# A change to a kernel

A Trainium2 kernel in raw Bass. Each change is traced through the code before it is run; then its result is given, and at the end why.

## The inputs

From the reference program:

~~~python
kernel_name = 'mk_hybrid_d2_jaxref_r8_ea5b22'
~~~

The reference program's inputs, by name, type and shape:

~~~text
L0_attn_a_hidden_states: float32 [2, 1024, 128]
L0_attn_a_attention_mask: float32 [4, 128]
L0_attn_a_rel_embeddings: float32 [64, 128]
L0_attn_a_Wq: float32 [128, 128]
L0_attn_a_bq: float32 [128]
L0_attn_a_Wk: float32 [128, 128]
L0_attn_a_bk: float32 [128]
L0_attn_a_Wv: float32 [128, 128]
L0_attn_a_bv: float32 [128]
L0_attn_a_Wo: float32 [128, 128]
L0_attn_a_bo: float32 [128]
L0_attn_a_ln_scale: float32 [128]
L0_attn_a_ln_bias: float32 [128]
L0_attn_b_Wz: float32 [128, 128]
L0_attn_b_bz: float32 [128]
L0_attn_b_Wx: float32 [128, 128]
L0_attn_b_bx: float32 [128]
L0_attn_b_WB: float32 [128, 16]
L0_attn_b_bB: float32 [16]
L0_attn_b_WC: float32 [128, 16]
L0_attn_b_bC: float32 [16]
L0_attn_b_Wdt: float32 [128, 128]
L0_attn_b_bdt: float32 [128]
L0_attn_b_A_log: float32 [128, 16]
L0_attn_b_Wout: float32 [128, 128]
L0_attn_b_bout: float32 [128]
L0_ffn_wqkv: float32 [2, 128, 1536]
L0_ffn_q_scale: float32 [2, 64]
L0_ffn_k_scale: float32 [2, 64]
L0_ffn_wo: float32 [2, 512, 128]
L0_ffn_ln_g: float32 [2, 128]
L0_ffn_ln_b: float32 [2, 128]
L0_ffn_w1: float32 [2, 128, 682]
L0_ffn_b1: float32 [2, 682]
L0_ffn_w2: float32 [2, 341, 128]
L0_ffn_b2: float32 [2, 128]
L1_attn_a_Wq: float32 [128, 256]
L1_attn_a_Wk: float32 [128, 256]
L1_attn_a_Wv: float32 [128, 256]
L1_attn_a_Wo: float32 [256, 128]
L1_attn_a_lambda_q1: float32 [16, 8]
L1_attn_a_lambda_k1: float32 [16, 8]
L1_attn_a_lambda_q2: float32 [16, 8]
L1_attn_a_lambda_k2: float32 [16, 8]
L1_attn_a_rms_scale: float32 [16]
L1_attn_b_w_qkv: float32 [6, 128, 384]
L1_attn_b_w_out: float32 [6, 128, 128]
L1_attn_b_b_out: float32 [6, 128]
L1_attn_b_gamma: float32 [6, 128]
L1_attn_b_beta: float32 [6, 128]
L1_ffn_w_gate: int32 [384, 128]
L1_ffn_w_up: int32 [384, 128]
L1_ffn_w_down: int32 [128, 384]
~~~

## The kernel

This version passes the check below. Parts that the changes do not touch are left out, as marked.

~~~python
import math
from contextlib import ExitStack, contextmanager
import numpy as np
import concourse.bass as bass
from concourse import mybir
F32 = mybir.dt.float32
BF16 = mybir.dt.bfloat16
I32 = mybir.dt.int32
ALU = mybir.AluOpType
ACT = mybir.ActivationFunctionType
AX = mybir.AxisListType
P = 128
D = 128
TOK = 2048
NT = TOK // P
NCH = TOK // 512
class Stage:
    def __init__(self, nc, tag):
        self.nc, self.tag, self.stack, self.sems = nc, tag, ExitStack(), []
    def sb(self, name, shape, dt=F32):
        return self.stack.enter_context(self.nc.sbuf_tensor(f"{self.tag}_{name}", shape, dt))
    def ps(self, name, shape, dt=F32):
        return self.stack.enter_context(self.nc.psum_tensor(f"{self.tag}_{name}", shape, dt))
    def sem(self, name):
        s = self.nc.alloc_semaphore(name=f"{self.tag}_{name}")
        self.sems.append(s)
        return s
# ... lines 28 to 31 left out
    st = Stage(nc, tag)
# ... lines 33 to 37 left out
class Norm:
    def __init__(self, st, x, out, eps, tag=""):
# ... lines 40 to 46 left out
    def apply(self, eng, t, normed):
        eng.tensor_scalar(self.out[:, t, :], self.x[:, t, :], self.mean[:, t:t + 1], self.rstd[:, t:t + 1],
                          ALU.subtract, ALU.mult).then_inc(normed, 1)
    def vector(self, dve):
# ... lines 51 to 58 left out
        dve.tensor_scalar(mean[:], mean[:], 0.5, None, ALU.mult).then_inc(moments, 1)
        dve.tensor_tensor(diff[:], diff[:], diff[:], ALU.mult).then_inc(moments, 1)
        dve.tensor_scalar(ssq[:], ssq[:], 1.0 / D, self.eps, ALU.mult, ALU.add).then_inc(moments, 1)
        dve.wait_ge(moments, 6)
        dve.scalar_tensor_tensor(ssq[:], diff[:], 0.25, ssq[:], ALU.mult, ALU.add).then_inc(moments, 1)
# ... lines 64 to 79 left out
def layer_norm(nc, st, x, out, eps, tag=""):
# ... lines 81 to 91 left out
def norm_and_turn(nc, st, x, xn, xT, eps, ident, pt, load, affine=None, affine_loaded=None):
    norm = Norm(st, x, xn, eps)
    turned, kept = st.sem("nt_turned"), st.sem("nt_kept")
    with nc.Block() as block:
# ... lines 96 to 114 left out
        def _(act):
# ... lines 116 to 118 left out
            for c in range(NCH):
                act.wait_ge(turned, c + 1)
                dst = xT[:, c * 512:(c + 1) * 512]
                if affine is None:
                    act.activation(dst, pt[:, c % 2, :], ACT.Copy).then_inc(kept, 1)
                else:
                    act.activation(dst, pt[:, c % 2, :], ACT.Identity, bias=affine[:, 1:2],
                                   scale=affine[:, 0:1]).then_inc(kept, 1)
HEADS = 16
HD = D // HEADS
SEQ = 1024
BATCH = TOK // SEQ
QT = SEQ // P
# ... lines 132 to 181 left out
def attn_a_prepare(nc, x, d, cst, xn, vh, qh, kh, kf, tab, win, inv_scale):
    ident = cst["ident"]
    with stage(nc, "ap") as st:
# ... lines 185 to 200 left out
        far = st.sb("far", [2 * HEADS, 2, TOK])
# ... lines 202 to 221 left out
        def load(sp):
# ... lines 223 to 226 left out
            sp.dma_start(bkrow[:], d["L0_attn_a_bk"].rearrange("(o n) -> o n", o=1).to_broadcast([P, D])).then_inc(loaded, 16)
            sp.dma_start(bvrow[:], d["L0_attn_a_bv"].rearrange("(o n) -> o n", o=1).to_broadcast([P, D])).then_inc(loaded, 16)
# ... lines 229 to 233 left out
        with nc.Block() as block:
            @block.sync
            def _(sp):
                n = 0
                sp.wait_ge(filled, 3)
                for slot in range(2):
                    for side in range(2):
                        flat = win[slot, side].rearrange("t (p c) -> p t c", p=P)
# ... lines 242 to 252 left out
                for side, order in ((0, K_PARTS), (1, Q_PARTS)):
                    for r, part in enumerate(order):
                        for b in range(BATCH):
                            dst = tab[b * HEADS:(b + 1) * HEADS, r * HD:(r + 1) * HD, side * (P + 1):(side + 1) * (P + 1)]
                            sp.dma_start(dst, tparts[:, side, part, :]).then_inc(stored, 16)
# ... lines 258 to 280 left out
            def _(pe):
# ... lines 282 to 284 left out
                for side in range(2):
                    mm = pe.matmul(banks[:, 1 + side, 0:P + 3], posk[:], sel[:, side, :], start=True, stop=True)
# ... lines 287 to 310 left out
            def _(dve):
# ... lines 312 to 315 left out
                dve.tensor_scalar(table[:, 1, :], banks[:, 2, 0:P + 3], inv_scale, None, ALU.mult).then_inc(table_ready, 1)
                dve.wait_ge(table_ready, 2)
                for i in range(4):
                    dve.tensor_scalar(far_w[:, i // 2, i % 2, :], head_of[:], table[:, i // 2, P + 1 + i % 2:P + 2 + i % 2], None,
                                      ALU.mult).then_inc(farw_ready, 1)
# ... lines 321 to 327 left out
                for c in range(NCH):
                    cs = slice(c * 512, (c + 1) * 512)
                    dve.wait_ge(copied, 2 * c + 1)
                    dve.tensor_scalar(val[:, 0, cs], banks[:, 3, :], bq[:, 0:1], inv_scale, ALU.add, ALU.mult).then_inc(evac, 1)
# ... lines 332 to 336 left out
                for c in range(NCH):
                    dve.wait_ge(v_mm, c + 1)
                    b, k0 = 4 * c // QT, 4 * c % QT
                    dst = vh[:, k0:k0 + 4, b * HEADS:(b + 1) * HEADS, :].rearrange("p t g e -> p t (g e)")
                    src = banks[:, 5, :].rearrange("p (t n) -> p t n", t=4)
                    bv = bvrow[:].rearrange("p (o n) -> p o n", o=1).to_broadcast([P, 4, D])
                    dve.tensor_tensor(dst, src, bv, ALU.add).then_inc(v_ready, 1)
# ... lines 344 to 346 left out
                for c in range(NCH):
                    for i in range(2):
                        dve.wait_ge(far_mm, 2 * c + i + 1)
                        dve.tensor_copy(far[:, i, c * 512:(c + 1) * 512], banks[0:2 * HEADS, 6 + i, :]).then_inc(far_ready, 1)
                dve.wait_ge(fhigh, 1)
                dve.tensor_tensor(far_rest[:], far[:], far_parts[:, :, 0, :], ALU.subtract).then_inc(step, 1)
# ... lines 353 to 355 left out
            def _(act):
                act.wait_ge(evac, 8)
                for i in range(2):
                    act.activation(parts[:, i, 0, :], val[:, i, :], ACT.Copy).then_inc(high_done, 1)
                for i in range(2):
                    act.wait_ge(step, i + 1)
                    act.activation(parts[:, i, 1, :], rest[:, i, :], ACT.Copy).then_inc(mid_done, 1)
                act.wait_ge(far_ready, 2 * NCH)
                act.activation(far_parts[:, :, 0, :], far[:], ACT.Copy).then_inc(fhigh, 1)
                act.wait_ge(step, 3)
                act.activation(far_parts[:, :, 1, :], far_rest[:], ACT.Copy).then_inc(fmid, 1)
# ... lines 367 to 374 left out
def since(eng, sem, value):
    if not isinstance(value, int) or value > 0:
        eng.wait_ge(sem, value)
def attn_a_heads(nc, cst, ctx, vh, qh, kh, kf, tab, win):
    ident = cst["ident"]
    G = BATCH * HEADS
    NSTEP = 2 * QT
    PAIRS = QT // 2
    with stage(nc, "ah") as st:
        q_s = st.sb("q", [KROWS, 2, SEQ], BF16)
        kp_s = st.sb("kp", [KROWS, 2, SEQ], BF16)
# ... lines 386 to 391 stand in the diff
        probT = st.sb("probT", [P, 2, QT, P])
        v_s = st.sb("v", [P, 2, QT, VCOLS])
        outT = st.sb("outT", [P, 2, P])
        gather = st.sb("gather", [P, HD])
        negmax = st.sb("negmax", [P, 2])
        rowsum = st.sb("rowsum", [P, 2, QT])
        rinv = st.sb("rinv", [P, 2, QT])
        masks = st.sb("masks", [P, 2, P])
        scores = st.ps("scores", [P, 2, 2, 512])
        turned = st.ps("turned", [P, QT, P])
        BW = 2 * (P + 1)
        shared = st.ps("shared", [P, 2, 512])
        outp = shared[:, 0, BW:BW + P]
        ctxp = shared[:, 1, BW:BW + QT * HD].rearrange("p (t e) -> p t e", t=QT)
        mask_loaded = st.sem("mask_loaded")
# ... lines 407 to 413 stand in the diff
        v_clear, v_placed = st.sem("v_clear"), st.sem("v_placed")
        pv_done, out_kept, gathered = st.sem("pv_done"), st.sem("out_kept"), st.sem("gathered")
        rinv_ready, ctx_kept = st.sem("rinv_ready"), st.sem("ctx_kept")
        def passes(eng, run):
            run(0, True, False)
            with eng.Fori(1, G // 2 - 1) as i:
                run(i, False, False)
            run(G // 2 - 1, False, True)
        with nc.Block() as block:
            @block.sync
            def _(sp):
                def load_head(g, par):
                    sp.dma_start(q_s[:, par, :], qh[g]).then_inc(ops_loaded[par], 16)
                    for side, k_s in enumerate((kp_s, km_s)):
                        sp.dma_start(k_s[0:STACK, par, :], kh[g]).then_inc(ops_loaded[par], 16)
                        sp.dma_start(k_s[STACK:KROWS, par, :], kf[side, g]).then_inc(ops_loaded[par], 16)
                    sp.dma_start(tb_s[:, par, :], tab[g]).then_inc(ops_loaded[par], 16)
# ... lines 431 to 437 stand in the diff
                        sp.wait_ge(win_stored, 64 * g + 32 * (half + 1))
                        for side, buf in ((1, pwin), (0, cwin)):
                            src = win[par, side][:, 0:2 * P * P].rearrange("t (p c) -> p t c", p=P)
                            sp.dma_start(buf[:, par, tiles, :], src[:, tiles, :]).then_inc(win_loaded[par][half], 16)
                def run(i, first, last):
                    for par in range(1 if last else 2):
                        g1 = 2 * i + par + 1
                        since(sp, window_added, QT * (g1 - 1))
                        load_head(g1, 1 - par)
                        window_trip(g1, 1 - par)
                sp.dma_start(masks[:, 0, :], cst["mask_c"]).then_inc(mask_loaded, 16)
                sp.dma_start(masks[:, 1, :], cst["mask_p"]).then_inc(mask_loaded, 16)
                sp.dma_start(gather[:], cst["gather8"]).then_inc(mask_loaded, 16)
# ... lines 451 to 454 left out
            def _(pe):
                def band_tiles(pair, par):
                    for k in range(2):
                        ts = slice((2 * pair + k) * P, (2 * pair + k + 1) * P)
                        pe.matmul(shared[:, k, 0:P + 1], q_s[0:STACK, par, ts], tb_s[:, par, 0:P + 1], start=True,
                                  stop=True)
                        mm = pe.matmul(shared[:, k, P + 1:BW], kp_s[0:STACK, par, ts], tb_s[:, par, P + 1:BW],
                                       start=True, stop=True)
                    mm.then_inc(band_mm, 1)
# ... lines 464 to 487 left out
                def turn(n, s):
                    pe.wait_ge(probs_ready, n + 1)
                    since(pe, kept_a, n)
                    since(pe, kept_v, n)
# ... lines 492 to 494 left out
                def times_v(n, s, g):
# ... lines 496 to 499 left out
                    since(pe, out_kept, n)
# ... lines 501 to 505 left out
                def add_parts(n, s, g):
                    pe.wait_ge(out_kept, n + 1)
                    if s % QT == 0:
                        since(pe, ctx_kept, g)
                    pe.matmul(ctxp[:, s % QT, :], outT[:, s % 2, :], gather[:], start=True,
                              stop=True).then_inc(gathered, 1)
                def run(i, first, last):
                    for s in range(NSTEP):
                        n, par, t = NSTEP * i + s, s // QT, s % QT
                        more = not (last and par == 1)
                        if t in (0, PAIRS - 1):
                            pe.wait_ge(win_loaded[par][t // (PAIRS - 1)], 32 * (i + 1))
                        if not (first and s < 2):
# ... lines 519 to 525 stand in the diff
                            add_parts(*back(i, s, 3, NSTEP))
                        if not (first and s < 1):
                            turn(n - 1, s - 1)
                        if more and t < PAIRS:
                            if t == 0:
                                pe.wait_ge(ops_loaded[1 - par], 96 * (i + 1 + par))
                            if not (first and s < 2):
                                pe.wait_ge(out_kept, n - 1)
                            if t == 2:
                                since(pe, ctx_kept, 2 * i + par)
                            band_tiles(t, 1 - par)
# ... lines 537 to 545 stand in the diff
                turn(QT * G - 1, NSTEP - 1)
                add_parts(*back(G // 2, 0, 2, NSTEP))
                times_v(*back(G // 2, 0, 1, NSTEP))
# ... lines 549 to 562 stand in the diff
                    dve.tensor_copy(outT[:, s % 2, :], outp).then_inc(out_kept, 1)
                def keep_ctx(g, par):
                    dve.wait_ge(probs_ready, QT * (g + 1))
                    dve.reciprocal(rinv[:, par, :], rowsum[:, par, :]).then_inc(rinv_ready, 1)
                    dve.wait_ge(rinv_ready, g + 1)
                    dve.wait_ge(gathered, QT * (g + 1))
                    over = rinv[:, par, :].rearrange("p (t e) -> p t e", e=1).to_broadcast([P, QT, HD])
                    dve.tensor_tensor(ctx[:, :, g, :], ctxp[:], over, ALU.mult).then_inc(ctx_kept, 1)
                def keep_turned(n, s):
                    dve.wait_ge(probs_turned, n + 1)
                    since(dve, pv_done, n - 1)
                    dve.tensor_copy(probT[:, s % 2, QT // 2:QT, :], turned[:, QT // 2:QT, :]).then_inc(kept_v, 1)
                def run(i, first, last):
                    for s in range(NSTEP):
                        n, par, t = NSTEP * i + s, s // QT, s % QT
                        if t % PAIRS == 0:
                            dve.wait_ge(win_loaded[par][t // PAIRS], 32 * (i + 1))
# ... lines 580 to 583 left out
                        dve.tensor_tensor(row[:, lo:hi], row[:, lo:hi], cwin[:, par, t, off:off + hi - lo],
                                          ALU.add).then_inc(window_added, 1)
                        dve.wait_ge(window_added, n + 1)
                        dve.tensor_reduce(negmax[:, s % 2:s % 2 + 1], row, AX.X, ALU.max, negate=True).then_inc(max_ready, 1)
                        if not (first and s < 2):
                            keep_out(n - 2, s)
                        if t == 2 and not (first and par == 0):
# ... lines 591 to 603 stand in the diff
                keep_turned(n - 1, NSTEP - 1)
                keep_out(n - 1, NSTEP - 1)
                keep_ctx(G - 1, 1)
            @block.scalar
            def _(act):
                def keep_turned(n, s):
# ... lines 610 to 620 stand in the diff
                        if s % QT == 0 and not first:
                            act.wait_ge(rinv_ready, 2 * i + s // QT - 1)
# ... lines 623 to 628 stand in the diff
            def _(pool):
# ... lines 630 to 637 stand in the diff
    with stage(nc, "af") as st:
        wo = st.sb("wo", [D, D])
        rows = st.sb("rows", [P, 3, D])
        ctxT = st.sb("ctxT", [D, 2, P])
        y = st.sb("y", [P, NT, D])
        z = st.sb("z", [P, NT, D])
        banks = st.ps("banks", [P, 4, 512])
# ... lines 645 to 648 left out
        with nc.Block() as block:
            @block.sync
            def _(sp):
                sp.dma_start(wo[:], d["L0_attn_a_Wo"]).then_inc(loaded, 16)
                for i, name in enumerate(("bo", "ln_scale", "ln_bias")):
                    src = d["L0_attn_a_" + name].rearrange("(o n) -> o n", o=1).to_broadcast([P, D])
# ... lines 655 to 670 left out
            def _(act):
                for t in range(NT):
# ... lines 673 to 675 left out
                    act.activation(ctxT[:, t % 2, :], banks[:, t % 2, 0:P], ACT.Copy).then_inc(kept, 1)
# ... lines 677 to 686 left out
        with nc.Block() as block:
            @block.vector
            def _(dve):
                for t in range(NT):
                    dve.tensor_tensor(z[:, t, :], z[:, t, :], rows[:, 1, :], ALU.mult).then_inc(scaled, 1)
# ... lines 692 to 699 left out
FF_HD = 64
# ... lines 701 to 705 left out
NEG = -1e30
def ffn_constants():
    f4 = np.float32
    half = np.arange(0, FF_HD, 2, dtype=f4)
    inv_freq = (f4(1.0) / np.power(f4(10000.0), half / f4(FF_HD))).astype(f4)
    t = np.arange(SEQ, dtype=f4)
    freqs = t[:, None] * inv_freq[None, :]
    base = ((half + f4(0.4 * FF_HD)) / f4(1.4 * FF_HD)).astype(f4)
# ... lines 714 to 723 left out
    mask = np.where(np.stack([allowed, first], axis=1), 0.0, NEG).astype(f4)
# ... lines 725 to 727 left out
    return {"rot": np.ascontiguousarray(rot), "local_mask": mask, "shift": shift}
# ... lines 729 to 740 left out
def row_of(ap, n):
    return ap.rearrange("(o n) -> o n", o=1).to_broadcast([n, ap.shape[0]])
# ... lines 743 to 752 left out
def ffn_qkv(nc, u, d, cst, layer, tag, qT, kT, v_own, v_prev):
    ident = cst["ident"]
    QK = (2, FF_HEADS, FF_HD)
    with stage(nc, tag) as st:
# ... lines 757 to 775 left out
        with nc.Block() as block:
            @block.sync
            def _(sp):
                sp.dma_start(w[:], d["L0_ffn_wqkv"][layer]).then_inc(loaded, 16)
                sp.dma_start(srow[:, 0, :], d["L0_ffn_q_scale"][bass.ts(layer, 1), :].to_broadcast([P, FF_HD])).then_inc(loaded, 16)
                sp.dma_start(srow[:, 1, :], d["L0_ffn_k_scale"][bass.ts(layer, 1), :].to_broadcast([P, FF_HD])).then_inc(loaded, 16)
# ... lines 782 to 791 left out
            def _(pe):
                def turn_h(c):
                    since(pe, h_kept, 2 * c)
# ... lines 795 to 797 left out
                def turn(t):
                    pe.wait_ge(k_scaled, t + 1)
                    pe.wait_ge(q_scaled, t + 1)
                    since(pe, kept, 2 * t)
# ... lines 802 to 809 left out
                for t in range(NT):
# ... lines 811 to 813 left out
                    since(pe, products, 3 * (t - 1))
                    since(pe, squared, t - 1)
# ... lines 816 to 818 left out
                    since(pe, v_kept, t)
# ... lines 820 to 827 left out
            def _(act):
                def keep(t):
                    act.wait_ge(turned, t + 1)
                    for i, (buf, pad) in enumerate(((qT, 0), (kT, FF_WIN))):
                        src = tp[:, i, :].rearrange("p (c n) -> p c n", c=FF_PAIRS)
                        act.activation(buf[:, :, pad + t * P:pad + (t + 1) * P], src, ACT.Copy).then_inc(kept, 1)
                def keep_h(c):
                    act.wait_ge(h_turned, c + 1)
                    act.activation(hT[0:64, c * 512:(c + 1) * 512], hp[0:64, :], ACT.Copy).then_inc(h_kept, 1)
                    n = 512 if (c + 1) * 512 % SEQ else 511
                    act.activation(hT[64:P, c * 512 + 1:c * 512 + 1 + n], hp[64:P, 0:n], ACT.Copy).then_inc(h_kept, 1)
                act.wait_ge(filled, 4)
                keep_h(0)
                for t in range(NT + 3):
                    if t < NT:
                        act.wait_ge(qk_done, t + 1)
                        since(act, summed, t - 1)
# ... lines 845 to 848 left out
                    if t < NT:
                        act.wait_ge(v_done, t + 1)
                        act.activation(v_own[:, t, :, 0:FF_HD], vp[:].rearrange("p (h e) -> p h e", h=FF_HEADS),
                                       ACT.Copy).then_inc(v_kept, 1)
# ... lines 853 to 857 left out
            def _(dve):
                dve.wait_ge(loaded, 64)
                half = FF_HD // 2
                for i in range(2):
                    cosrow = srow[:, i, :].rearrange("p (o e) -> p o e", o=1).to_broadcast([P, QT, FF_HD])
                    dve.tensor_tensor(rot[:, i, 0], rot[:, i, 0], cosrow, ALU.mult).then_inc(table_ready, 1)
                    for a, b in ((0, half), (half, 0)):
                        sinrow = srow[:, i, b:b + half].rearrange("p (o e) -> p o e", o=1).to_broadcast([P, QT, half])
                        dve.tensor_tensor(rot[:, i, 1, :, a:a + half], rot[:, i, 1, :, a:a + half], sinrow,
                                          ALU.mult).then_inc(table_ready, 1)
                dve.wait_ge(table_ready, 6)
                def times_cos(t):
                    dve.wait_ge(squared, t + 1)
                    since(dve, turned, t - 3)
                    src = qk[:, t % 2].rearrange("p i (h e) -> p i h e", e=FF_HD)
                    cosb = rot[:, :, 0, t % QT, :].rearrange("p i (o e) -> p i o e", o=1).to_broadcast([P, *QK])
                    dve.tensor_tensor(tc[:, t % 4], src, cosb, ALU.mult).then_inc(products, 1)
                def times_sin(t):
                    since(dve, rotated, 2 * (t - 1))
                    src = qk[:, t % 2].rearrange("p i (h e) -> p i h e", e=FF_HD)
                    for a, b in ((0, half), (half, 0)):
                        sinb = rot[:, :, 1, t % QT, a:a + half].rearrange("p i (o e) -> p i o e", o=1)
                        dve.tensor_tensor(ts_[:, t % 2, :, :, a:a + half], src[:, :, :, b:b + half],
                                          sinb.to_broadcast([P, 2, FF_HEADS, half]), ALU.mult).then_inc(products, 1)
                def clip(t):
                    dve.wait_ge(rooted, t + 1)
                    since(dve, q_scaled, t - 1)
                    since(dve, k_scaled, t - 1)
                    dve.tensor_scalar(rn[:, t % 2], norm[:, t % 2], 1e-12, None, ALU.max).then_inc(clipped, 1)
                for t in range(NT + 1):
# ... lines 888 to 896 left out
                    if t < NT:
                        since(dve, clipped, t - 1)
                        dve.tensor_reduce(norm[:, t % 2], sq[:, t % 2], AX.X, ALU.add).then_inc(summed, 1)
                    if t >= 1:
# ... lines 901 to 903 left out
                        rnb = rn[:, r % 2, 1, :].rearrange("p (h o) -> p h o", o=1).to_broadcast([P, FF_HEADS, FF_HD])
                        dve.tensor_tensor(tc[:, r % 4, 1], tc[:, r % 4, 1], rnb, ALU.mult).then_inc(k_scaled, 1)
            @block.gpsimd
            def _(pool):
# ... lines 908 to 913 left out
                for t in range(NT + 1):
# ... lines 915 to 918 left out
                    if t >= 1:
# ... lines 920 to 922 left out
                        rnb = rn[:, r % 2, 0, :].rearrange("p (h o) -> p h o", o=1).to_broadcast([P, FF_HEADS, FF_HD])
                        pool.tensor_tensor(tc[:, r % 4, 0], tc[:, r % 4, 0], rnb, ALU.mult).then_inc(q_scaled, 1)
def ffn_windows(nc, u, d, cst, layer, tag, qT, kT, v_own, v_prev):
    ident = cst["ident"]
    HB = FF_HEADS // 2
    with stage(nc, tag) as st:
        wo = st.sb("wo", [P, FF_PAIRS, D])
        mask = st.sb("mask", [P, 2, P])
# ... lines 931 to 948 left out
        with nc.Block() as block:
            @block.sync
            def _(sp):
                sp.dma_start(wo[:], d["L0_ffn_wo"][layer].rearrange("(c p) n -> p c n", p=P)).then_inc(loaded, 16)
                sp.dma_start(mask[:], d["local_mask"]).then_inc(loaded, 16)
            @block.tensor
            def _(pe):
                def score(t):
# ... lines 957 to 959 left out
                    for b in range(2):
                        pe.matmul(scores[:, b, :], identb[:], maskb[:, which].rearrange("p h n -> p (h n)"),
                                  start=True, stop=False, skip_group_check=True)
                        for h4 in range(HB):
                            rows, pair = slice(b * 64, b * 64 + 64), h4
                            for w in range(2):
                                k0 = t * P + w * FF_WIN
                                mm = pe.matmul(scores[w * 64:w * 64 + 64, b, h4 * P:(h4 + 1) * P],
                                               qT[rows, pair, t * P + w * 64:t * P + w * 64 + 64],
                                               kT[rows, pair, k0:k0 + P], start=False,
# ... lines 970 to 978 left out
                def times_v(t):
                    pe.wait_ge(t_kept, t + 1)
                    since(pe, o_ready, 2 * t)
# ... lines 982 to 987 left out
                def turn_o(t):
                    pe.wait_ge(o_ready, 2 * t + 2)
                    since(pe, oT_kept, t)
# ... lines 991 to 994 left out
                def project(t):
                    pe.wait_ge(oT_kept, t + 1)
                    since(pe, added, t)
# ... lines 998 to 1014 left out
            def _(act):
                def keep(t):
                    act.wait_ge(probs_turned, t + 1)
                    since(act, pv_done, t - 1)
                    act.activation(probT[:, t % 2], turned[:].rearrange("p b (h n) -> p (b h) n", h=HB), ACT.Copy).then_inc(t_kept, 1)
                def keep_o(t):
                    act.wait_ge(o_turned, t + 1)
                    since(act, projected, t - 1)
                    act.activation(oT[:, t % 2].rearrange("p c n -> p (c n)"), oTp[:], ACT.Copy).then_inc(oT_kept, 1)
# ... lines 1024 to 1034 left out
            def _(dve):
                dve.wait_ge(loaded, 32)
                dve.tensor_copy(maskb[:], mask[:].rearrange("p k (o n) -> p k o n", o=1).to_broadcast([P, 2, HB, P])).then_inc(cast, 1)
                dve.tensor_copy(identb[:], ident[:]).then_inc(cast, 1)
                def normalise(t):
                    dve.wait_ge(pv_done, t + 1)
                    sums = outp[:, :, 0:HB * 65].rearrange("p b (h e) -> p b h e", e=65)
                    since(dve, o_ready, 2 * (t - 1))
                    since(dve, o_turned, t - 1)
                    dve.reciprocal(rinv[:, t % 2].rearrange("p (b h o) -> p b h o", b=2, o=1), sums[:, :, :, 64:65]).then_inc(inverted, 1)
                    dve.wait_ge(inverted, t + 1)
                    for b in range(2):
                        rb = rinv[:, t % 2, b * HB:(b + 1) * HB].rearrange("p (h o) -> p h o", o=1).to_broadcast([P, HB, FF_HD])
                        dve.tensor_tensor(o[:, t % 2, b * HB:(b + 1) * HB, :], sums[:, b, :, 0:FF_HD], rb, ALU.mult).then_inc(o_ready, 1)
# ... lines 1049 to 1051 left out
                for t in range(NT + 4):
                    if t < NT:
# ... lines 1054 to 1060 left out
                        for b in range(2):
                            mb = mx[:, t % 2, b * HB:(b + 1) * HB].rearrange("p (h o) -> p h o", o=1).to_broadcast([P, HB, P])
# ... lines 1063 to 1067 left out
def ffn_glu(nc, u, d, cst, layer, tag):
    ident, shift = cst["ident"], cst["shift"]
    with stage(nc, tag) as st:
# ... lines 1071 to 1084 left out
        with nc.Block() as block:
            @block.sync
            def _(sp):
# ... lines 1088 to 1095 left out
                sp.dma_start(b2[:], d["L0_ffn_b2"][bass.ts(layer, 1), :].to_broadcast([P, D])).then_inc(loaded, 16)
# ... lines 1097 to 1108 left out
            def _(act):
                act.activation(h[:, :, 0:64], u[:, :, 0:64], ACT.Copy)
# ... lines 1111 to 1116 left out
        with nc.Block() as block:
# ... lines 1118 to 1143 left out
            def _(pool):
                b2v = b2[:].rearrange("p (o n) -> p o n", o=1).to_broadcast([P, NT, D])
# ... lines 1146 to 1156 left out
            def _(dve):
# ... lines 1158 to 1162 left out
                for c in range(NCH):
                    for j, (a, b) in enumerate(HID_CUT):
# ... lines 1165 to 1168 left out
                        dve.scalar_tensor_tensor(hid[0:b - a, c % 2, j, :], banks[0:b - a, j, :], b1[0:b - a, j:j + 1],
                                                 act_g[0:b - a, c % 2, j, :], ALU.add, ALU.mult).then_inc(hid_done, 1)
# ... lines 1171 to 1187 left out
def attn_b_prepare(nc, x, d, cst, xn, xT, banks, z, dt, dtx):
    with stage(nc, "bp") as st:
# ... lines 1190 to 1201 left out
        with nc.Block() as block:
# ... lines 1203 to 1223 left out
            def _(dve):
# ... lines 1225 to 1238 left out
                dve.tensor_tensor(dtx[:], dtx[:], dt[:], ALU.mult).then_inc(dtx_ready, 1)
def attn_b_scan(nc, d, xT, banks, dt, dtx, y):
    with stage(nc, "bs") as st:
# ... lines 1242 to 1253 left out
        with nc.Block() as block:
# ... lines 1255 to 1288 left out
            def _(dve):
                dve.wait_ge(loaded, 80)
                for i in range(2):
                    src = wrow[:, i, :].rearrange("p (n o) -> p n o", o=1).to_broadcast([D, NSTATE, D])
                    dve.tensor_copy(wrep[:, i, :, :], src).then_inc(repeated, 1)
                dve.wait_ge(a_exp, 1)
                dve.tensor_scalar(a[:], a[:], -1.0, None, ALU.mult).then_inc(a_ready, 1)
                def feed(k):
# ... lines 1297 to 1301 left out
                    dve.scalar_tensor_tensor(inp[:, k % 2, :], banks[:, bank:bank + 2, :].rearrange("p b c -> p (b c)"),
                                             brow[:, 0, n:n + 1], dtx[:, tok:tok + SEQ], ALU.add, ALU.mult).then_inc(inp_ready, 1)
                def scan(k):
# ... lines 1305 to 1308 left out
                    dve.tensor_tensor_scan(h[:, k % 2, :], decay[:, k % 2, :], inp[:, k % 2, :], 0.0, ALU.mult,
                                           ALU.add).then_inc(scanned, 1)
                def weigh(k):
# ... lines 1312 to 1317 left out
                    dve.scalar_tensor_tensor(hc[:, k % 2, :], banks[:, bank:bank + 2, :].rearrange("p b c -> p (b c)"),
                                             brow[:, 1, n:n + 1], h[:, k % 2, :], ALU.add, ALU.mult).then_inc(hc_ready, 1)
# ... lines 1320 to 1335 left out
def attn_b_finish(nc, x, d, banks, z, y):
    with stage(nc, "bf") as st:
# ... lines 1338 to 1340 left out
        with nc.Block() as block:
# ... lines 1342 to 1355 left out
            def _(dve):
                for c in range(NCH):
                    cs = slice(c * 512, (c + 1) * 512)
                    dve.tensor_tensor(y[:, cs], y[:, cs], z[:, cs], ALU.mult).then_inc(gated, 1)
                dve.wait_ge(loaded, 32)
                bv = b[:].rearrange("p (o n) -> p o n", o=1).to_broadcast([P, NT, D])
# ... lines 1362 to 1367 left out
DF_HD = 8
# ... lines 1369 to 1382 left out
def diff_prepare(nc, x, d, cst, qh, kh, vh, neglam):
    ident = cst["ident"]
    WD = HEADS * DF_V
    with stage(nc, "dp") as st:
# ... lines 1387 to 1401 left out
        def load(sp):
            for i, name in enumerate("qkv"):
                sp.dma_start(w[:, i, :], d["L1_attn_a_W" + name]).then_inc(loaded, 16)
            for i, name in enumerate(("q1", "k1", "q2", "k2")):
                src = d["L1_attn_a_lambda_" + name].rearrange("(o h) e -> o (h e)", o=1).to_broadcast([P, HEADS * DF_HD])
                sp.dma_start(lamrow[:, i, :], src).then_inc(loaded, 16)
        norm_and_turn(nc, st, x, xn, xT, 1e-5, ident, banks[:, 0:2, :], load)
        with nc.Block() as block:
            @block.sync
            def _(sp):
                for r in range(UNITS):
                    sp.wait_ge(split, r + 1)
                    dst_all, order = ((qh, Q_PARTS), (kh, K_PARTS))[r // 2]
                    for b in range(BATCH):
                        g0 = b * HEADS + r % 2 * 8
                        for j, part in enumerate(order):
                            dst = dst_all[2 * g0:2 * g0 + 16, j * DF_HD:(j + 1) * DF_HD, :]
                            sp.dma_start(dst, parts[:, r % 2, part, b * SEQ:(b + 1) * SEQ]).then_inc(stored[r % 2], 16)
# ... lines 1420 to 1439 left out
            def _(act):
                act.wait_ge(lam_step, 3)
                act.activation(lam[:], lam[:], ACT.Exp).then_inc(lam_exp, 1)
                for r in range(UNITS):
# ... lines 1444 to 1446 left out
                    act.activation(parts[:, r % 2, 0, :], val[:, r % 2, :], ACT.Copy).then_inc(high, 1)
                    act.wait_ge(less, r + 1)
                    act.activation(parts[:, r % 2, 1, :], rest[:, r % 2, :], ACT.Copy).then_inc(mid, 1)
            @block.vector
            def _(dve):
                dve.wait_ge(loaded, 7 * 16)
                for i in range(2):
                    dve.tensor_tensor(lamprod[:, i, :], lamrow[:, 2 * i, :], lamrow[:, 2 * i + 1, :], ALU.mult).then_inc(lam_step, 1)
                dve.wait_ge(lam_step, 2)
                dve.tensor_reduce(lam[:], lamprod[:].rearrange("p i (h e) -> p i h e", e=DF_HD), AX.X, ALU.add).then_inc(lam_step, 1)
                for r in range(UNITS):
                    for c in range(NCH):
# ... lines 1459 to 1462 left out
                        dve.tensor_scalar(val[:, r % 2, c * 512:(c + 1) * 512], banks[:, c % 2, :], factor, None,
                                          ALU.mult).then_inc(evac, 1)
# ... lines 1465 to 1468 left out
                for t in range(NT // 2):
                    dve.wait_ge(v_mm, t + 1)
                    b, k0 = 2 * t // QT, 2 * t % QT
                    dst = vh[:, k0:k0 + 2, b * HEADS:(b + 1) * HEADS, :].rearrange("p t g e -> p t (g e)")
                    dve.tensor_copy(dst, banks[:, 2 + t % 2, :].rearrange("p (t n) -> p t n", t=2)).then_inc(v_ready, 1)
# ... lines 1474 to 1478 left out
def diff_heads(nc, cst, d, ctx, vh, qh, kh, neglam):
    ident = cst["ident"]
    G = BATCH * HEADS
    NSTEP = 2 * QT
    M2 = 64
    with stage(nc, "dh") as st:
        q_s = st.sb("q", [P, 2, SEQ], BF16)
        k_s = st.sb("k", [P, 2, SEQ], BF16)
        mask = st.sb("mask", [P, P])
# ... lines 1488 to 1503 left out
        mask_loaded, cast = st.sem("mask_loaded"), st.sem("cast")
# ... lines 1505 to 1517 left out
        with nc.Block() as block:
            @block.sync
            def _(sp):
# ... lines 1521 to 1525 left out
                def run(i, first, last):
                    for par in range(1 if last else 2):
                        g1 = 2 * i + par + 1
                        since(sp, scored[1], QT * (g1 - 1))
                        load_head(g1, 1 - par)
                sp.dma_start(mask[:], d["causal"]).then_inc(mask_loaded, 16)
                sp.dma_start(gather[:], cst["gather16"]).then_inc(mask_loaded, 16)
# ... lines 1533 to 1535 left out
            def _(pe):
# ... lines 1537 to 1552 left out
                def turn(n, s, g):
                    t = s % QT
                    pe.wait_ge(combined, n + 1)
                    since(pe, turned_kept, n)
# ... lines 1557 to 1599 left out
            def _(dve):
                dve.wait_ge(mask_loaded, 32)
                dve.tensor_copy(maskb[:], mask[:]).then_inc(cast, 1)
# ... lines 1603 to 1608 left out
                def take_coef(n, s, g):
                    dve.wait_ge(inverted, n + 1)
                    since(dve, combined, n - 1)
                    dve.scalar_tensor_tensor(coef[:, s % 2:s % 2 + 1], rinv[:, s // QT, s % QT, 1:2],
                                             rowsum[:, s // QT, s % QT, 0:1], neglam[:, bass.ts(g, 1)],
                                             ALU.mult, ALU.mult).then_inc(coef_ready, 1)
                def combine(n, s, g):
# ... lines 1616 to 1618 left out
                    dve.scalar_tensor_tensor(both[:, s % 2, 0:width], prob[:, s % 2, 1, 0:width], coef[:, s % 2:s % 2 + 1],
                                             prob[:, s % 2, 0, 0:width], ALU.mult, ALU.add).then_inc(combined, 1)
# ... lines 1621 to 1625 left out
                def keep_ctx(g, par):
                    dve.wait_ge(gathered, QT * (g + 1))
                    over = rinv[:, par, :, 0:1].to_broadcast([P, QT, DF_V])
                    dve.tensor_tensor(ctx[:, :, g, :], ctxp[:], over, ALU.mult).then_inc(ctx_kept, 1)
# ... lines 1630 to 1656 left out
            def _(act):
                def keep_turned(n, s, g):
# ... lines 1659 to 1661 left out
                    act.activation(probT[:, s % 2, 0:t + 1, :], turned[:, 0:t + 1, :], ACT.Copy).then_inc(turned_kept, 1)
# ... lines 1663 to 1687 left out
def diff_finish(nc, x, d, cst, ctx):
    ident = cst["ident"]
    G = BATCH * HEADS
    with stage(nc, "dz") as st:
# ... lines 1692 to 1700 left out
        with nc.Block() as block:
# ... lines 1702 to 1706 left out
            def _(act):
# ... lines 1708 to 1710 left out
                for t in range(NT):
# ... lines 1712 to 1714 left out
                    act.activation(oT[:, t % 2, :, :], banks[:, t % 2, 0:2 * P].rearrange("p (c n) -> p c n", c=2),
                                   ACT.Copy).then_inc(kept, 1)
            @block.vector
            def _(dve):
                dve.wait_ge(loaded, 32)
                dve.tensor_scalar(srow[:], srow[:], 1.0 - LAMBDA_INIT, None, ALU.mult).then_inc(s_ready, 1)
# ... lines 1721 to 1723 left out
                dve.tensor_scalar(ms[:], ms[:], 1.0 / DF_V, 1e-5, ALU.mult, ALU.add).then_inc(meaned, 1)
# ... lines 1725 to 1728 left out
                for qt in range(QT):
                    rb = ms[:, qt, :].rearrange("p (g o) -> p g o", o=1).to_broadcast([P, G, DF_V])
                    dve.tensor_tensor(ctx[:, qt], ctx[:, qt], rb, ALU.mult).then_inc(scaled, 1)
                for qt in range(QT):
                    sb_ = srow[:].rearrange("p (o e) -> p o e", o=1).to_broadcast([P, G, DF_V])
                    dve.wait_ge(scaled, qt + 1)
                    dve.tensor_tensor(ctx[:, qt], ctx[:, qt], sb_, ALU.mult).then_inc(weighted, 1)
# ... lines 1736 to 1759 left out
def swiglu(nc, x, d, cst, tag):
    ident = cst["ident"]
    with stage(nc, tag) as st:
# ... lines 1763 to 1778 left out
        with nc.Block() as block:
# ... lines 1780 to 1813 left out
            def _(dve):
                dve.wait_ge(loaded, 48)
                dve.tensor_scalar(w[:], wi[:], DEQUANT, None, ALU.mult).then_inc(w_ready, 1)
# ... lines 1817 to 1820 left out
                for k in range(NCH * SW_CUT):
# ... lines 1822 to 1826 left out
                    dve.tensor_tensor(hid[:, c % 2, j, :], banks[:, 3 + j, :], act_g[:, c % 2, j, :], ALU.mult).then_inc(hid_done, 1)
# ... lines 1828 to 1842 left out
def linear_layer(nc, y, d, cst, layer):
    ident = cst["ident"]
    with stage(nc, "ll") as st:
# ... lines 1846 to 1866 left out
        def load(sp):
# ... lines 1868 to 1871 left out
            sp.dma_start(bo[:], d["L1_attn_b_b_out"][bass.ts(layer, 1), :].to_broadcast([P, D])).then_inc(loaded, 16)
        norm_and_turn(nc, st, y, h, hT, 1e-5, ident, banks[:, 6:8, :], load, affine, (loaded, 80))
        with nc.Block() as block:
# ... lines 1875 to 1927 left out
            def _(act):
                for b in range(BATCH):
# ... lines 1930 to 1938 left out
                    act.activation(vT[:, b, :], two(banks[:, 4:6, :]), ACT.Copy).then_inc(v_kept, 1)
                    act.wait_ge(q_turned, b + 1)
                    act.activation(q[:, b].rearrange("p t n -> p (t n)"), two(banks[:, 6:8, :]), ACT.Copy).then_inc(q_kept, 1)
                for b in range(BATCH):
                    act.wait_ge(mw_done, b + 1)
                    act.activation(mw[:, b, :], banks[:, 5, 0:D], ACT.Copy).then_inc(mw_kept, 1)
            @block.vector
            def _(dve):
# ... lines 1947 to 1954 left out
                for b in range(BATCH):
# ... lines 1956 to 1959 left out
                    dve.tensor_tensor(k[:, b], k[:, b], kb, ALU.mult).then_inc(k_ready, 1)
                for b in range(BATCH):
                    dve.wait_ge(m_done, b + 1)
                    dve.wait_ge(q_inv, b + 1)
                    dve.tensor_scalar(mT[:, b, :], banks[:, 4, 0:D], qinv[:, b:b + 1], None, ALU.mult).then_inc(m_kept, 1)
# ... lines 1965 to 2031 left out
~~~

## The check

Each version is built for the chip and then run in the instruction-level simulator with its race detector on. The run must end, and the outputs must be finite and agree with the reference within bounds. A version can fail by a data race, a semaphore race, a deadlock, NaN or inf, wrong values, a read of memory that it has not written, or a refusal by the build. The simulator fills memory that was never written with NaN and refuses most reads of bytes that still belong to an earlier tile.

## Change 1, to the kernel above

~~~diff
--- before.py
+++ after.py
@@ -386,6 +386,8 @@
         km_s = st.sb("km", [KROWS, 2, SEQ], BF16)
         tb_s = st.sb("tb", [STACK, 2, 2 * (P + 1)], BF16)
         band = st.sb("band", [P, 2, QT, P])
+        raw = st.sb("raw", [P, 2, 2, 2, P + 1])
+        far = st.sb("far", [P, 2, 2, P])
         cwin = st.sb("cwin", [P, 2, QT, 2 * P])
         pwin = st.sb("pwin", [P, 2, QT, 2 * P])
         prob = st.sb("prob", [P, 2, SEQ])
@@ -407,7 +409,7 @@
         ops_loaded = [st.sem(f"ops_loaded{i}") for i in range(2)]
         win_stored = st.sem("win_stored")
         win_loaded = [[st.sem(f"win_loaded{i}_{half}") for half in range(2)] for i in range(2)]
-        band_mm, band_kept = st.sem("band_mm"), st.sem("band_kept")
+        band_mm, band_raw, far_masked, band_kept = (st.sem(n) for n in ("band_mm", "band_raw", "far_masked", "band_kept"))
         base_done, window_added = st.sem("base_done"), st.sem("window_added")
         max_ready, probs_ready = st.sem("max_ready"), st.sem("probs_ready")
         probs_turned, kept_a, kept_v = st.sem("probs_turned"), st.sem("kept_a"), st.sem("kept_v")
@@ -431,7 +433,7 @@
                 def window_trip(g, par):
                     for half in range(2):
                         tiles = slice(half * PAIRS, (half + 1) * PAIRS)
-                        sp.wait_ge(band_kept, 2 * QT * g + QT * (half + 1))
+                        sp.wait_ge(band_kept, PAIRS * g + PAIRS // 2 * (half + 1))
                         for side in range(2):
                             dst = win[par, side].rearrange("t (p c) -> p t c", p=P)[:, tiles, 0:P]
                             sp.dma_start(dst, band[:, side, tiles, :]).then_inc(win_stored, 16)
@@ -519,7 +521,7 @@
                             pe.wait_ge(probs_ready, n - 1)
                         base(s)
                         if more and 1 <= t <= PAIRS:
-                            pe.wait_ge(band_kept, 4 * (PAIRS * (2 * i + par + 1) + t))
+                            pe.wait_ge(band_raw, PAIRS * (2 * i + par + 1) + t)
                         if not (first and s < 2):
                             times_v(*back(i, s, 2, NSTEP))
                         if not (first and s < 3):
@@ -537,9 +539,9 @@
                 pe.wait_ge(mask_loaded, 48)
                 pe.wait_ge(ops_loaded[0], 96)
                 for pair in range(PAIRS):
-                    since(pe, band_kept, 4 * pair)
+                    since(pe, band_raw, pair)
                     band_tiles(pair, 0)
-                pe.wait_ge(band_kept, 4 * PAIRS)
+                pe.wait_ge(band_raw, PAIRS)
                 passes(pe, run)
                 times_v(*back(G // 2, 0, 2, NSTEP))
                 add_parts(*back(G // 2, 0, 3, NSTEP))
@@ -549,14 +551,6 @@
                 add_parts(*back(G // 2, 0, 1, NSTEP))
             @block.vector
             def _(dve):
-                def keep_band(pair, pairs):
-                    dve.wait_ge(band_mm, pairs)
-                    for k in range(2):
-                        for side in range(2):
-                            o = side * (P + 1)
-                            dve.scalar_tensor_tensor(band[:, side, 2 * pair + k, :], masks[:, side, :],
-                                                     shared[:, k, o + P:o + P + 1], shared[:, k, o:o + P],
-                                                     ALU.mult, ALU.add).then_inc(band_kept, 1)
                 def keep_out(n, s):
                     dve.wait_ge(pv_done, n + 1)
                     since(dve, gathered, n - 1)
@@ -591,13 +585,6 @@
                             keep_ctx(2 * i + par - 1, 1 - par)
                         if not (first and s < 1):
                             keep_turned(n - 1, s - 1)
-                        if t < PAIRS and not (last and par == 1):
-                            if t == 0:
-                                dve.wait_ge(win_stored, 64 * (2 * i + par + 1))
-                            keep_band(t, PAIRS * (2 * i + par + 1) + t + 1)
-                dve.wait_ge(mask_loaded, 48)
-                for pair in range(PAIRS):
-                    keep_band(pair, pair + 1)
                 passes(dve, run)
                 n = QT * G
                 keep_out(n - 2, NSTEP - 2)
@@ -610,11 +597,18 @@
                     act.wait_ge(probs_turned, n + 1)
                     since(act, pv_done, n - 1)
                     act.activation(probT[:, s % 2, 0:QT // 2, :], turned[:, 0:QT // 2, :], ACT.Copy).then_inc(kept_a, 1)
+                def keep_band(pair, pairs):
+                    act.wait_ge(band_mm, pairs)
+                    since(act, band_kept, pairs - 2)
+                    act.activation(raw[:, pair % 2].rearrange("p k s c -> p k (s c)"), shared[:, :, 0:BW],
+                                   ACT.Copy).then_inc(band_raw, 1)
                 def run(i, first, last):
                     for s in range(NSTEP):
-                        n = NSTEP * i + s
+                        n, par, t = NSTEP * i + s, s // QT, s % QT
                         if not (first and s < 1):
                             keep_turned(n - 1, s - 1)
+                        if 1 <= t <= PAIRS and not (last and par == 1):
+                            keep_band(t - 1, PAIRS * (2 * i + par + 1) + t)
                         act.wait_ge(max_ready, n + 1)
                         if not (first and s < 2):
                             act.wait_ge(probs_turned, n - 1)
@@ -623,6 +617,8 @@
                         act.activation(prob[:, s % 2, :], scores[:, s % 2, :, :].rearrange("p b c -> p (b c)"), ACT.Exp,
                                        bias=negmax[:, s % 2:s % 2 + 1],
                                        accum_out=rowsum[:, s // QT, s % QT:s % QT + 1]).then_inc(probs_ready, 1)
+                for pair in range(PAIRS):
+                    keep_band(pair, pair + 1)
                 passes(act, run)
                 keep_turned(QT * G - 1, NSTEP - 1)
             @block.gpsimd
@@ -630,8 +626,25 @@
                 def run(i, first, last):
                     for par in range(2):
                         place_v(pool, v_s, vh, HD, v_placed, pv_done, 2 * i + par, par, first)
+                        if not (last and par == 1):
+                            pool.wait_ge(win_stored, 64 * (2 * i + par + 1))
+                            for pair in range(PAIRS):
+                                finish_band(pair, PAIRS * (2 * i + par + 1) + pair + 1)
+                def finish_band(pair, pairs):
+                    pool.wait_ge(band_raw, pairs)
+                    since(pool, band_kept, pairs - 1)
+                    pair_of = raw[:, pair % 2]
+                    mask = masks[:].rearrange("p (k s) c -> p k s c", k=1).to_broadcast([P, 2, 2, P])
+                    pool.tensor_tensor(far[:], mask, pair_of[:, :, :, P:P + 1].to_broadcast([P, 2, 2, P]),
+                                       ALU.mult).then_inc(far_masked, 1)
+                    pool.wait_ge(far_masked, pairs)
+                    dst = band[:, :, 2 * pair:2 * pair + 2, :].rearrange("p s k c -> p k s c")
+                    pool.tensor_tensor(dst, pair_of[:, :, :, 0:P], far[:], ALU.add).then_inc(band_kept, 1)
                 pool.memset(v_s[:], 0.0).then_inc(v_clear, 1)
                 pool.wait_ge(v_clear, 1)
+                pool.wait_ge(mask_loaded, 48)
+                for pair in range(PAIRS):
+                    finish_band(pair, pair + 1)
                 passes(pool, run)
 def attn_a_finish(nc, x, d, cst, xn, ctx):
     ident = cst["ident"]
~~~

### Trace

1. The diff, hunk by hunk.
 - New SBUF tiles `raw [P,2,2,2,P+1]` (4128 bytes a partition) and `far [P,2,2,P]` (2048 bytes).
 - New semaphores `band_raw` and `far_masked`. `band_kept` now counts one per pair, not four.
 - SP `window_trip`: the wait becomes `PAIRS * g + PAIRS // 2 * (half + 1)`.
 - PE `run`: after `base(s)` the wait moves from `band_kept` to `band_raw`, value `PAIRS * (2 * i + par + 1) + t`.
 - PE prologue: `since(pe, band_raw, pair)` and `wait_ge(band_raw, PAIRS)`.
 - DVE: `keep_band`, its prologue and its `mask_loaded` and `win_stored` waits are removed.
 - ACT: a new `keep_band` copies `shared[:, :, 0:BW]` (both banks) to `raw`, in a prologue and in `run` after `keep_turned`.
 - Pool: `finish_band` builds `band` from `raw`, `masks` and `far`, in a prologue and after `place_v`.

2. Counts. PAIRS = 4 and QT = 8. For head g, half 0, SP waits for 4g + 2 and for half 1 4g + 4. `finish_band` raises `band_kept` once per pair, and pair p of head g makes it 4g + p + 1. Half 0 covers tiles 0..3, which are pairs 0 and 1, so 4g + 2 is exact. The old constants counted four writes a pair (8 for two pairs), so they agree after division by four.

3. Legality of the new operands. `raw`, `far`, `masks` and `band` are all SBUF, so Pool touches no PSUM, which the Trainium skill's PSUM page forbids it. The mask view is `[P,1,2,P]` broadcast to `[P,2,2,P]`, and the far column `[P,2,2,1]` broadcasts likewise. `dst` reorders s and k to `[P,2,2,P]`. All have three free dimensions. ACT reads `[P,2,258]` from fp32 PSUM and writes `[P,2,258]` to SBUF, so the shapes match. The SBUF total cannot be formed, since VCOLS and the outer tiles are not given; growth is 6176 bytes.

4. Is `raw` or `far` reused too early? ACT waits for `band_kept >= pairs - 2` before filling slot `pair % 2`, so the slot's previous reader has completed. Pool waits for `band_kept >= pairs - 1` before rewriting `far`, and for `far_masked >= pairs` before reading it. Both close. `masks` is guarded by Pool's `pool.wait_ge(mask_loaded, 48)`, and the removed `win_stored` wait reappears on Pool before `band` is rewritten.

5. Do ACT and DVE meet in the banks of `shared`? `keep_out` reads `outp` in bank 0 and `keep_ctx` reads `ctxp` in bank 1. At step n PE waits for `band_raw` before `times_v(n-2)`, so DVE's `keep_out(n-2)` follows ACT's read of the earlier pair. PE then waits for `out_kept >= n - 1` before `band_tiles(t)`, so ACT's next read follows `keep_out(n-2)`. At t = 2, `since(pe, ctx_kept, 2 * i + par)` puts `keep_ctx` before `band_tiles(2)`. The orderings hold, provided these waits can be met.

6. Prologue by hand. PE issues pair 0 (`band_mm` 1). ACT `keep_band(0, 1)` makes `band_raw` 1, PE goes on with pair 1, and so on to `band_raw` 4. From the third pair, ACT needs `band_kept >= 1`, which Pool supplies once `masks` is loaded. `wait_ge(band_raw, 4)` passes. Pool finishes four pairs, `band_kept` is 4, and SP runs the window trip of head 0. No cycle here.

7. First trip, i = 0, `first` true, s = 0 (n = 0, par 0, t = 0). PE: `base(0)`, no `band_raw` wait as t = 0, no `turn`, then `band_tiles(0, 1)` after its operand wait, making `band_mm` 5. DVE adds the windows and produces `max_ready` 1. ACT: `keep_turned` is skipped (s < 1), `keep_band` is skipped (t = 0), and the exponential makes `probs_ready` 1.

8. Second trip, s = 1 (n = 1, t = 1). PE issues `base(1)`, then `pe.wait_ge(band_raw, PAIRS * (2 * i + par + 1) + t)` = 4·1 + 1 = 5. `band_raw` stands at 4 after the prologue, so it needs ACT's `keep_band(0, 5)`. Only after this wait in program order comes `turn(n - 1, s - 1)` = `turn(0, 0)`, the transposes for tile 0.

9. Does ACT reach `keep_band(0, 5)`? Its s = 1 body begins with `if not (first and s < 1): keep_turned(n - 1, s - 1)`, that is `keep_turned(0, 0)`, whose first line is `act.wait_ge(probs_turned, n + 1)` = 1. `keep_band(t - 1, ...)` stands after it in the same stream.

10. Who raises `probs_turned` to 1? The increment line of `turn` is among left-out lines 492 to 494, but the semaphore signals the transposes into `turned`, which both `keep_turned` functions copy out. The printed PE calls make `turn(n - 1, s - 1)` at s = 1 the first `turn`, and there is none before `passes`. No other printed code could signal tile 0's transpose earlier. So PE waits on `band_raw` 5 from ACT, and ACT waits on `probs_turned` 1 from PE. Neither wait can be passed by later work, because each engine's instruction stream is taken in order; the tensor engine's reorder window pulls only weight loads ahead, by the Trainium skill's TensorE page.

11. Could the old order have hidden this cycle? The deleted DVE code called `keep_band(t, ...)` at the end of the previous step, s = 0, before any wait on the next `turn`. The pair was drained in step n - 1, while PE's wait stood in step n. On ACT the drain moved into step n, behind `keep_turned(n - 1)`. The cycle comes from that move.

12. Remaining places. DVE at s = 1 stops at its own `keep_turned(0, 0)` on `probs_turned`, so it cannot release anyone. Pool waits for `band_raw` 5 in `finish_band(0, 5)` at the latest. SP waits for `band_kept` 6 for head 1. All stand behind the same cycle.

13. Weighing. Space and operand legality show no visible fault, and the bank and buffer orders close. The cycle of steps 8 to 10 is met on every schedule at the second step of the first pass, before any output is written. The forecast is a hang: PE on `band_raw >= 5`, ACT on `probs_turned >= 1`.

Verdict before the run: it deadlocks (chance of passing: 3 in 100).

### Result

The version deadlocked.

~~~text
DeadlockException: Deadlock detected!
simulate(): machine quiescent with 14 timeline(s) still parked — deadlock:
  Core 0: ACT waits for PE, PE waits for ACT.
  The program has branches, so an instruction said to be still to come may never run.
  Core 0: ACT is stuck at I-3057 (Activation, kernel.py:599): ah_probs_turned (Sem118) is 0 and must be >= 1. PE I-696 (Matmult, kernel.py:495) would add 1, but comes 8 instructions after I-688, where PE is stuck; 47 more instructions would add to it.
  Core 0: PE is stuck at I-688 (EventSemaphore, just before 
~~~

## Trying a fix

Step 9 found this: ACT I-3057 needs `probs_turned` >= 1 inside `keep_turned`, ahead of `keep_band`; PE I-688, likely the `band_raw` wait, precedes I-696. The message is cut there. Draining before `keep_turned` supplies `band_raw` while preserving PE's bank protection; every band step is covered.

~~~diff
--- before.py
+++ after.py
@@ -606,8 +606,8 @@
                     for s in range(NSTEP):
                         n, par, t = NSTEP * i + s, s // QT, s % QT
+                        if 1 <= t <= PAIRS and not (last and par == 1):
+                            keep_band(t - 1, PAIRS * (2 * i + par + 1) + t)
                         if not (first and s < 1):
                             keep_turned(n - 1, s - 1)
-                        if 1 <= t <= PAIRS and not (last and par == 1):
-                            keep_band(t - 1, PAIRS * (2 * i + par + 1) + t)
                         act.wait_ge(max_ready, n + 1)
                         if not (first and s < 2):
~~~

At step n, `keep_band` needs matmuls issued by PE in step n - 1, so `band_raw` can rise before `turn(n - 1)`. From the third pair it also needs Pool, whose `band_kept` chain depends on older stores and likely on older `pv_done` counts in `place_v`. Counts and tile sizes stay unchanged. The remaining risks are the unknown SBUF total and a wait in left-out lines; neither looks probable. Chance of passing: 88 in 100.

The patched version passed the check.

The pass confirms the new order on ACT, the counts as they stood and the space; the patched version was not run on a chip. It cures the fault and keeps the whole change. It gives up some freedom: ACT's `keep_turned` now stands behind `band_mm` and, through `band_kept`, behind Pool. By the printed order, draining on ACT the pair that PE issues in step n - 1 at the end of that same step should also serve. The forecast's words on `place_v` rest on left-out lines.

## Why change 1 failed

The rule comes from the code: each stream meets its waits in the order written, so a drain must not stand behind a wait whose increment its producer issues only after that drain. Before the change, DVE drained each pair at the end of the step that made it, ahead of the next step's waits. The Trainium skill's TensorE page lets the queue pull only weight loads ahead, so a chip would hang as well (not run).

The trace in hindsight. Steps 8 to 10 decided it. Step 10 rested on the left-out body of `turn` for the increment; the message settles it, since it names the PE instruction that would add 1 and puts it after the one where PE is stuck. The message is cut before PE's semaphore, so step 8's value of 5 rests on the code. Step 3 left the SBUF total open; the version reached the simulator and the patched version passed with the same tiles, which settles that they fit. The pass shows no second fault behind the first.

To carry over. When a drain moves to another engine, set that engine's waits beside the producer's for the first two loop trips and check that the drain is issued before any wait whose increment stands behind the producer's wait on that drain.
